# Cross-attention with residual, then top-two mixture-of-experts feed-forward layer

A Trainium2 kernel in raw Bass, and a series of changes to it. Each change is traced through the code, then its result is given.

The kernel handles 2048 tokens as `NB` = 16 blocks of `P` = 128. In and just after the attention turns PE forms scores, weighted values and output products, DVE takes the row maxima and second normalisation, and Pool scatters each normalised row twice into the DRAM tensor `x_rows`, grouped by expert. Then `NT` = 40 expert tiles pass through a pipeline with lags 0 to 3: SP loads a tile into `xg`, PE, ACT and DVE compute the feed-forward result into `yt`, and Pool scatters it into `y_rows`. The last `SUMMED` = 2 tiles are not scattered; PE adds them through one-hot matrices in `chosen_rows`, and DVE adds the rows that SP loads back into `ys`. Several buffers share storage, and explicit semaphores order writers, readers and reuse across engines.

## The inputs

The reference program's inputs, by name, type and shape:

~~~text
x: float32 [16, 128, 128]
ctx_2048: float32 [16, 128, 256]
mask_BxS2_fk1: float32 [16, 128]
g_xattn: float32 [1]
g_ffn: float32 [1]
L0_xattn_W_src: float32 [256, 256]
L0_xattn_b_src: float32 [256]
L0_xattn_W_tgt: float32 [128, 128]
L0_xattn_b_tgt: float32 [128]
L0_xattn_W_out: float32 [128, 256]
L0_xattn_b_out: float32 [128]
L0_ffn_w1: float32 [8, 352, 128]
L0_ffn_w2: float32 [8, 128, 352]
L0_ffn_w3: float32 [8, 352, 128]
L0_ffn_new_w1: float32 [1, 352, 128]
L0_ffn_new_w2: float32 [1, 128, 352]
L0_ffn_new_w3: float32 [1, 352, 128]
L0_ffn_gate_weight: float32 [8, 128]
L0_ffn_new_gate_weight: float32 [1, 128]
L0_ffn_gate_bias: float32 [1]
~~~

## The kernel

This version passes the check below. Parts that the changes do not touch are left out, as marked.

~~~python
from contextlib import ExitStack
import concourse.bass as bass
from concourse import mybir
ALU = mybir.AluOpType
ACT = mybir.ActivationFunctionType
AX = mybir.AxisListType
F32 = mybir.dt.float32
BF16 = mybir.dt.bfloat16
I32 = mybir.dt.int32
F32R = mybir.dt.float32r
P = 128
NB = 16
D = 128
FC = 2
H, HD = 8, 16
HP = 32
UN = 4
NG = NB // UN
GT = UN * P
NE, HID = 9, 352
CH = [0, 128, 224]
NC = len(CH)
KH_POOL, KH_DVE = 1, 2
HH, RH = H // 2, P // 2
NT = 2 * NB + NE - 1
TR, YR = 8, 16
PARTS = [slice(0, 4), slice(4, 8), slice(8, 12), slice(12, 14), slice(14, 16)]
RW = D + 2
SUMMED, BY_PE = 2, (1, 2, 3)
C_ID, C_WEIGHT = D, D + 1
CAP = NB * P + P
EARLY = (TR, TR)
TILES = EARLY + (NT - sum(EARLY),)
PACK, SHIFT = TR // 2, NE
NOWHERE = 1 << 20
SCALE = HD ** -0.5
MASKED = -1.0e30
LN_EPS = 1e-5
TOP_EPS = 1e-20
KNEE = 8.0
FLOOR = -88.72
STRETCH = 1024.0
SWITCH = 3
FIRST = {"ident": P, "head_rows": HH, "gates": 2, "b_key": 1, "b_qry": 1, "b_val": D}
CONSTS = {"mask_t": NB, "b_res": D, "rows_below": P, "experts": NE, "first_rows": NE, "first_ids": 2 * UN, "nowhere": 1, "gate_b": NE, "rows_of": P, "blocks": NB}
ROW_CONSTS = {"first_tiles": NE, "experts_upto": NE * NE, "tiles": NT, "digits": NT}
ROUNDER = 1.5 * 2.0 ** 23
NCTX, WARM = 3, 24
def build(nc, x, ctxT, mask, first, consts, row_consts, w_srcT, w_tgtT, w_outT, w13T, w2T, gateT, x_rows, y_rows, out):
    with ExitStack() as ctx:
        def sb(name, shape, dt=F32):
            return ctx.enter_context(nc.sbuf_tensor(name, shape, dt))
        def ps(name, shape):
            return ctx.enter_context(nc.psum_tensor(name, shape, F32))
        def sem(name):
            return ctx.enter_context(nc.semaphore(name))
# ... lines 57 to 66 left out
        w_tgt = sb("w_tgt", [P, D])
        w_out, w_outg = sb("w_out", [P, 2, D]), sb("w_outg", [P, 2, D])
        b_key, b_qry, b_val = part["b_key"], part["b_qry"], part["b_val"]
        b_res, b_resg, mask_t = part["b_res"], sb("b_resg", [P, D]), part["mask_t"]
        bias_b = sb("bias_b", [P, NB * P], BF16)
        share = sb("share", [P, P], BF16)
        minus_half, minus_one, spare = sb("minus_half", [P, UN]), sb("minus_one", [P, UN]), sb("spare", [P, 3 * D], BF16)
        xs = sb("xs", [P, NB, D])
        st1, mv1 = sb("st1", [P, NB, 6]), sb("mv1", [P, NB, 2])
        ve1, rs1 = sb("ve1", [P, NB]), sb("rs1", [P, NB])
        less1, off1 = sb("less1", [P, NB]), sb("off1", [P, NB])
        qT = sb("qT", [P, (NB + 1) * P])
        vals, factors = sb("vals", [P, NB, H, HD + 1]), sb("factors", [P, NB, HD + 1])
        v_cur = sb("v_cur", [P, UN, H, HP])
        less, probs = sb("less", [P, 2, H]), sb("probs", [P, 2, H, P])
# ... lines 82 to 86 left out
        GZ = UN * NE
# ... lines 88 to 97 left out
        slot_f, slot = sb("slot_f", [P, 2, UN]), sb("slot", [P, 2, 2, UN], I32)
        stage = sb("stage", [P, 2, 2, UN, RW])
        in_tiles, tile_count, tiles_of = sb("in_tiles", [1, NE]), sb("tile_count", [1, NE]), sb("tiles_of", [1, NE])
        upto, end, jump = sb("upto", [1, NE, NE]), sb("end", [1, NE]), sb("jump", [1, NE])
        reach, step_of, used = sb("reach", [1, NE + 1]), sb("step_of", [1, NE]), sb("used", [1, NE + 1])
        jumped, row_f, row_of = sb("jumped", [1, NT, NE]), sb("row_f", [1, NT]), sb("row_of", [1, NT], I32)
        passed, expert_f = sb("passed", [1, NT, NE]), sb("expert_f", [1, NT])
        digits, packed_f = sb("digits", [1, NT]), sb("packed_f", [1, NT // PACK])
        experts_packed = sb("experts_packed", [1, NT // PACK + 1], I32)
        pads = sb("pads", [P, NE, RW])
        ids_in = sb("ids_in", [P, YR], I32)
        xg, xg_high, xg_low, ids, zero = sb("xg", [P, TR, RW]), sb("xg_high", [P, 2, P], F32R), sb("xg_low", [P, 2, P], F32R), sb("ids", [P, YR], I32), sb("zero", [P, 1], I32)
        flat = [t[:].rearrange("p a h t -> p (a h t)") for t in (probs, probsT)]
        gated, hid = (flat[0][:, i * 2 * HID:(i + 1) * 2 * HID].rearrange("p (r h) -> p r h", r=2) for i in range(2))
        hidT = flat[1][:, 0:2 * NC * P].rearrange("p (r c t) -> p r c t", r=2, c=NC)
        yt = vals[:].rearrange("p b h d -> p (b h d)")[:, 0:YR * D].rearrange("p (r d) -> p r d", r=YR)
        kheads = sb("kheads", [P, HH, NB * P])
        ys = kheads[:].rearrange("p h t -> p (h t)")[:, 0:2 * NB * D].rearrange("p (b c d) -> p b c d", b=NB, c=2)
        chosen_rows = kheads[:].rearrange("p h t -> p (h t)")[:, 2 * NB * D:(2 + SUMMED) * NB * P].rearrange("p (s b t) -> p s b t", s=SUMMED, b=NB)
        token, apart = sb("token", [P, SUMMED]), sb("apart", [P, SUMMED, NB])
        w13_high, w13_low = sb("w13_high", [P, NE, 2, HID], F32R), sb("w13_low", [P, NE, 2, HID], F32R)
        with ExitStack() as projections:
            mask_b, ctx_r, xn1, xn1T, kT = (projections.enter_context(nc.sbuf_tensor(n, shape, F32)) for n, shape in (
                ("mask_b", [P, NB * P]), ("ctx_r", [P, NCTX, FC, GT]), ("xn1", [P, 2, UN, D]), ("xn1T", [P, 2, GT]), ("kT", [P, 2, GT])))
        w2 = sb("w2", [P, NE, NC, D])
        score_ps = ps("score_ps", [P, 2, H, P])
        pt_ps = ps("pt_ps", [P, 2, UN, P])
# ... lines 125 to 132 left out
        ld_ctx, ld_msk = [sem(f"ld_ctx{n}") for n in range(NG)], [sem(f"ld_msk{n}") for n in range(NG)]
        ld_w2, st_pad = sem("ld_w2"), sem("st_pad")
        ld_w13 = [sem(f"ld_w13_{n}") for n in range(NE // 3)]
        st_rows = [sem(f"st_rows{n}") for n in range(UN)]
        ld_tile = [sem(f"ld_tile{n}") for n in range(TR)]
        st_last = [sem(f"st_last{n}") for n in range(UN)]
        st_y = [sem(f"st_y{n}") for n in range(YR)]
        ld_y = [sem(f"ld_y{n}") for n in range(len(PARTS))]
        x2_stored, x2_back, st_out = sem("x2_stored"), sem("x2_back"), sem("st_out")
        dve_chain, act_chain, pool_set, table_chain = sem("dve_chain"), sem("act_chain"), sem("pool_set"), sem("table_chain")
        scaled_w = sem("scaled_w")
        stats1, var1, rstd1, ln1 = sem("stats1"), sem("var1"), sem("rstd1"), sem("ln1")
        scale1 = sem("scale1")
# ... lines 146 to 150 left out
        pt_a, pt_b, pt_copied, pv, o_copied = sem("pt_a"), sem("pt_b"), sem("pt_copied"), sem("pv"), sem("o_copied")
        o_turned, rdened, normed, ul_turned, ul_copied = (sem(n) for n in ("o_turned", "rdened", "normed", "ul_turned", "ul_copied"))
        o_mm, x2_done, eps_added, var2, rstd2, ln2 = (sem(n) for n in (
            "o_mm", "x2_done", "eps_added", "var2", "rstd2", "ln2"))
        lg_mm, lg_kept, lg_ready, sig_exp, route_chain = (sem(n) for n in (
            "lg_mm", "lg_kept", "lg_ready", "sig_exp", "route_chain"))
        spaced = sem("spaced")
        ids_cast, ids_copied, kept, w_high, w_low = sem("ids_cast"), sem("ids_copied"), sem("kept"), sem("w_high"), sem("w_low")
        pad_set, chosen, ranked, ranks_kept, weighed, label_set, rows_known, table_set = (sem(n) for n in (
            "pad_set", "chosen", "ranked", "ranks_kept", "weighed", "label_set", "rows_known", "table_set"))
        x_turned, x_high, x_low, h1_mm, h3_mm, silu_done, hid_done = (sem(n) for n in (
            "x_turned", "x_high", "x_low", "h1_mm", "h3_mm", "silu_done", "hid_done"))
        hid_turned, hid_copied, y_mm, y_done, y_added = (sem(n) for n in ("hid_turned", "hid_copied", "y_mm", "y_done", "y_added"))
        last_copied, st_zero, token_known, row_chosen, summed, last_out, last_added = sem("last_copied"), sem("st_zero"), sem("token_known"), sem("row_chosen"), sem("summed"), sem("last_out"), sem("last_added")
        block = ctx.enter_context(nc.Block())
        def turns(step):
            for k in range(NB + 1):
                step(k, k % UN, k // UN)
        def routed(k, r, at):
            group, rest = divmod(k - at, UN)
            return group if r == at % UN and 0 <= group < NG else None
        def on(k, lag):
            return 0 <= k - lag < NB
        def after(b, n):
            return b >= n
        def tile_turns(step, between):
            for k in range(NT + 3):
                step(k, k % TR, k // TR)
                between(k)
        def has(k, lag):
            return 0 <= k - lag < NT
        def sum_bank(u):
            return bank[(2, 3, 6, 7)[u]]
        def in_switch(k):
            return k == SWITCH
        def is_last(t):
            return t == NT - 1
        @block.sync
        def _(sp):
            def load_x(n):
                sp.dma_start(xs[:, n * UN:(n + 1) * UN, :], x[:, n * UN:(n + 1) * UN, :]).then_inc(ld_x[n], 16)
            def load_ctx(j):
                cols = slice(j * GT, (j + 1) * GT)
                sp.dma_start(ctx_r[:, j % NCTX, :, :], ctxT[:, :, cols]).then_inc(ld_ctx[j], 16)
            def load_mask(j):
                cols = slice(j * GT, (j + 1) * GT)
                sp.dma_start(mask_b[:, cols], mask[cols].partition_broadcast(P)).then_inc(ld_msk[j], 16)
            def load_w13(n):
                sp.dma_start(w13_low[:, 3 * n:3 * n + 3].bitcast(F32), w13T[3 * n:3 * n + 3].rearrange("e p a b -> p e a b")).then_inc(ld_w13[n], 16)
# ... lines 200 to 219 left out
            sp.dma_start(x_rows[0:NE * CAP].rearrange("(p n r) w -> p n (r w)", p=P, r=NE),
                         pads[:].rearrange("p r w -> p (r w)").unsqueeze(1).to_broadcast([P, CAP // P, NE * RW])).then_inc(st_pad, 16)
            sp.wait_ge(scores, 2 * UN + 1)
            sp.dma_start(w2[:], w2T.rearrange("e p a b -> p e a b")).then_inc(ld_w2, 16)
            sp.dma_start(y_rows.rearrange("(p n) d -> p n d", p=P), pads[:, 0:1, 0:D].to_broadcast([P, 2 * NB, D])).then_inc(st_zero, 16)
            out_tok = out.rearrange("b t d -> (b t) d").rearrange("(p n) d -> p n d", p=P)
            AHEAD = 4
            for n in range(len(EARLY)):
# ... lines 228 to 232 left out
                for p in range(UN):
                    sp.wait_ge(st_rows[p], (NG - len(EARLY) + n) * 32)
                for r in range(TR):
                    if n >= 1:
                        sp.wait_ge(ids_cast, (n - 1) * TR + r + 1)
                        sp.wait_ge(y_done, (n - 1) * TR + r + 1)
                    row = rows[r] if r < AHEAD else sp.value_load(row_of[0:1, n * TR + r:n * TR + r + 1], min_val=0, max_val=NE * CAP)
                    sp.dma_start(xg[:, r, :], x_rows[bass.ds(row, P), :]).then_inc(ld_tile[r], 16)
            sp.wait_ge(rows_known, len(TILES))
            for p in range(UN):
                sp.wait_ge(st_last[p], 32)
            for t in range(sum(EARLY), NT):
                sp.wait_ge(ids_cast, t + 1 - TR)
                sp.wait_ge(y_done, t + 1 - TR)
                row = sp.value_load(row_of[0:1, t:t + 1], min_val=0, max_val=NE * CAP)
                sp.dma_start(xg[:, t % TR, :], x_rows[bass.ds(row, P), :]).then_inc(ld_tile[t % TR], 16)
            sp.wait_ge(x2_stored, 16)
            sp.wait_ge(ln2, NB)
            sp.dma_start(xs[:], out_tok).then_inc(x2_back, 16)
            for place in range(YR):
                sp.wait_ge(st_y[place], len(range(place, NT - SUMMED, YR)) * 16)
            y_tok = y_rows.rearrange("(p n c) d -> p n c d", p=P, c=2)
            sp.wait_ge(x2_back, 16)
            for g, here in enumerate(PARTS):
                sp.dma_start(ys[:, here, :, :], y_tok[:, here, :, :]).then_inc(ld_y[g], 16)
            for g, here in enumerate(PARTS):
                sp.wait_ge(y_added, 2 * g + 2)
                sp.dma_start(out_tok[:, here, :], xs[:, here, :]).then_inc(st_out, 16)
            sp.wait_ge(st_out, 16 * len(PARTS))
        @block.scalar
        def _(act):
# ... lines 264 to 276 left out
            def high(e):
                act.wait_ge(ld_w13[e // 3], 16)
                nc.scalar.copy(w13_high[:, e], w13_low[:, e].bitcast(F32)).then_inc(w_high, 1)
            norm(0)
            def scale_out():
                act.wait_ge(ld_out, 16)
                nc.scalar.activation(tgates[:], gates[:], ACT.Tanh).then_inc(act_chain, 1)
                act.wait_ge(act_chain, 1)
                nc.scalar.activation(w_outg[:], w_out[:], ACT.Copy, scale=tgates[:, 0:1]).then_inc(scaled_w, 1)
            def scale_bias():
                act.wait_ge(ld_rest, 16)
                nc.scalar.activation(b_resg[:], b_res[:], ACT.Copy, scale=tgates[:, 0:1]).then_inc(scaled_w, 1)
            act.wait_ge(ld_first, 16)
            for j in range(NG):
# ... lines 291 to 339 left out
            def sigmoid_exps(g):
                act.wait_ge(lg_ready, g + 1)
                if g >= 1:
                    act.wait_ge(weighed, g)
                nc.scalar.activation(sigs[:], logits[:], ACT.Exp, scale=-1.0).then_inc(sig_exp, 1)
            def turned_back(k):
                act.wait_ge(ul_turned, k - 1)
                if k >= 4:
                    act.wait_ge(o_mm, min(k - 3, NB))
                low, high = 0 if on(k, 2) else 1, 2 if on(k, 3) else 1
                nc.scalar.copy(ulT[:, k % 2, low:high, :], ps_b[:, low * P:high * P].rearrange("p (a t) -> p a t", a=high - low)).then_inc(ul_copied, 1)
# ... lines 351 to 353 left out
            def tile(k, r, i):
                if has(k, 0) and not in_switch(k):
                    act.wait_ge(x_turned, k + 1)
                    if k >= 2:
                        act.wait_ge(h3_mm, k - 1)
                    nc.scalar.copy(xg_high[:, r % 2, :], bank[6][:, 0:P]).then_inc(x_high, 1)
                if has(k, 1):
                    t, q = k - 1, (r - 1) % 2
                    act.wait_ge(h1_mm, t + 1)
                    if t >= 2:
                        act.wait_ge(hid_done, t - 1)
                    nc.scalar.activation(gated[:, q, :], bank[q][:, 0:HID], ACT.Silu).then_inc(silu_done, 1)
                if k == SWITCH - 1:
                    turned_back(NB + 2)
                if has(k, 3) and not in_switch(k):
                    t, place = k - 3, (r - 3) % TR
                    turn = i if r >= 3 else i - 1
                    act.wait_ge(y_mm, t + 1)
                    if t >= YR:
                        act.wait_ge(st_y[t % YR], t // YR * 16)
                    nc.scalar.activation(yt[:, t % YR, :], bank[1 if is_last(t) else 5][:, 0:D], ACT.Copy, scale=xg[:, place, C_WEIGHT:C_WEIGHT + 1]).then_inc(y_done, 1)
                if has(k, 2) and not is_last(k - 2) and not in_switch(k):
                    t, q = k - 2, r % 2
                    act.wait_ge(hid_turned, t + 1)
                    if t >= 2:
                        act.wait_ge(y_mm, t - 1)
                    nc.scalar.copy(hidT[:, q, :, :], bank[4][:, 0:NC * P].rearrange("p (c t) -> p c t", c=NC)).then_inc(hid_copied, 1)
            def between(k):
                if k == SWITCH - 1:
                    nc.scalar.preload_act_table(ACT.Exp)
                    sigmoid_exps(NG - 1)
                    nc.scalar.preload_act_table(ACT.Silu)
            tile_turns(tile, between)
            for u in range(BY_PE[0]):
                act.wait_ge(summed, u + 1)
                nc.scalar.copy(chosen_rows[:, 0, u * UN:(u + 1) * UN, :], sum_bank(u).rearrange("p (b d) -> p b d", b=UN)).then_inc(last_out, 1)
        @block.gpsimd
        def _(pool):
            nc.gpsimd.memset(ones[:], 1.0).then_inc(ones_set, 1)
            nc.gpsimd.memset(minus_half[:], -0.5)
            nc.gpsimd.memset(minus_one[:], -1.0)
            nc.gpsimd.memset(share[:], 1.0 / RH)
            nc.gpsimd.memset(zero[:], 0)
            nc.gpsimd.memset(vals[:, :, :, HD:HD + 1], 1.0)
            nc.gpsimd.memset(pads[:], 0.0).then_inc(pad_set, 1)
            pool.wait_ge(pad_set, 1)
            nc.gpsimd.memset(v_cur[:], 0.0).then_inc(pool_set, 1)
            pool.wait_ge(pool_set, 1)
            def rstd(j):
                here = slice(j * UN, (j + 1) * UN)
                pool.wait_ge(var1, j + 1)
                nc.gpsimd.tensor_tensor(rs1[:, here], ve1[:, here], minus_half[:], ALU.pow).then_inc(scale1, 1)
                nc.gpsimd.tensor_tensor(less1[:, here], mv1[:, here, 0], minus_one[:], ALU.mult).then_inc(scale1, 1)
                pool.wait_ge(scale1, 2 * j + 2)
                nc.gpsimd.tensor_tensor(off1[:, here], less1[:, here], rs1[:, here], ALU.mult).then_inc(rstd1, 1)
            rstd(0)
            pool.wait_ge(ld_first, 16)
            pool.wait_ge(ld_rest, 16)
            nc.gpsimd.tensor_copy(pads[:, :, C_ID], part["nowhere"].to_broadcast([P, NE])).then_inc(pad_set, 1)
            rstd(1)
            pool.wait_ge(scaled_w, 2)
            for j in range(NG):
# ... lines 416 to 423 left out
                here = xs[:, j * UN:(j + 1) * UN, :]
                nc.gpsimd.tensor_tensor(here, here, b_resg[:].unsqueeze(1).to_broadcast([P, UN, D]), ALU.add).then_inc(res_done, 1)
            def step(k, r, i):
                if on(k, 0):
                    if after(k, UN):
                        pool.wait_ge(pv, k - UN + 1)
                    nc.gpsimd.tensor_tensor(v_cur[:, r, :, 0:HD + 1], vals[:, k, :, :], factors[:, k:k + 1, :].to_broadcast([P, H, HD + 1]), ALU.mult).then_inc(v_set, 1)
                if on(k, 3):
                    rstd2_of(k - 3)
# ... lines 433 to 440 left out
            def keep(b):
                par, place = b // UN % 2, b % UN
                pool.wait_ge(ln2, b + 1)
                nc.gpsimd.tensor_copy(stage[:, par, 1, place, 0:D], stage[:, par, 0, place, 0:D]).then_inc(kept, 1)
            def rstd2_of(b):
                q = b % 2
                pool.wait_ge(var2, b + 1)
                nc.gpsimd.tensor_scalar(ve2[:, q:q + 1], mv2[:, q, 1:2], LN_EPS, None, ALU.add).then_inc(eps_added, 1)
                pool.wait_ge(eps_added, b + 1)
                nc.gpsimd.tensor_tensor(rs2[:, q:q + 1], ve2[:, q:q + 1], minus_half[:, 0:1], ALU.pow).then_inc(rstd2, 1)
            spaces = [0]
            def space(n):
                if spaces[0]:
                    pool.wait_ge(spaced, spaces[0])
                nc.gpsimd.memset(spare[:, 0:n], 0.0).then_inc(spaced, 1)
                spaces[0] += 1
                pool.wait_ge(spaced, spaces[0])
            def short_space():
                third = spaces[0] % 3
                if spaces[0] >= 3:
                    pool.wait_ge(spaced, spaces[0] - 2)
                nc.gpsimd.memset(spare[:, third * D:(third + 1) * D], 0.0).then_inc(spaced, 1)
                spaces[0] += 1
            def scatter(g, p, copies=(0, 1)):
                par = g % 2
                pool.wait_ge(label_set, g + 1)
                if g == 0 and p == 0:
                    pool.wait_ge(st_pad, 2 * 16)
                pool.wait_ge(kept, g * UN + p + 1)
                for c in copies:
                    if g >= NG - 2:
                        space(3 * D)
                    pool.indirect_dma_start(x_rows[:, :], bass.IndirectOffsetOnAxis(ap=slot[:, par, c, p:p + 1], axis=0), stage[:, par, c, p, :], None,
                                            bounds_check=last_slot, oob_is_err=False).then_inc(st_rows[p] if g < NG - 1 else st_last[p], 16)
            pool.wait_ge(v_done, NG + 1)
            pool.wait_ge(q_done, NG + 1)
            pool.wait_ge(bias_set, 2)
            last_slot = pool.to_reg(NE * CAP - 1)
            turns(step)
            last_row = pool.to_reg(2 * NB * P - 1)
            def tile(k, r):
                s = k % YR
                pool.wait_ge(ids_cast, k + 1)
                if k >= YR:
                    pool.wait_ge(st_y[s], k // YR * 16)
                nc.gpsimd.tensor_tensor(ids[:, s:s + 1], ids_in[:, s:s + 1], zero[:], ALU.add).then_inc(ids_copied, 1)
                pool.wait_ge(ids_copied, k + 1)
                if k == 0:
                    pool.wait_ge(st_zero, 16)
                if k < 3 * TR:
                    short_space()
                pool.wait_ge(y_done, k + 1)
                pool.indirect_dma_start(y_rows[:, :], bass.IndirectOffsetOnAxis(ap=ids[:, s:s + 1], axis=0), yt[:, s, :], None,
                                        bounds_check=last_row, oob_is_err=False).then_inc(st_y[s], 16)
            rstd2_of(NB - 2)
            scatter(NG - 2, 0)
            keep(NB - 2)
            rstd2_of(NB - 1)
            scatter(NG - 2, 1)
            scatter(NG - 2, 2)
            keep(NB - 1)
            scatter(NG - 2, 3)
            for k in range(NT - SUMMED):
                tile(k, k % TR)
                if k == 1:
# ... lines 506 to 508 left out
            for u in range(BY_PE[0]):
                here = slice(u * UN, (u + 1) * UN)
                pool.wait_ge(last_out, u + 1)
                nc.gpsimd.tensor_tensor(xs[:, here, :], xs[:, here, :], chosen_rows[:, 0, here, :], ALU.add).then_inc(last_added, 1)
        @block.vector
        def _(dve):
            links = [0]
            def link(ins):
                links[0] += 1
                ins.then_inc(dve_chain, 1)
                dve.wait_ge(dve_chain, links[0])
# ... lines 520 to 533 left out
            def mask_bias(j):
                cols = slice(j * GT, (j + 1) * GT)
                nc.vector.tensor_scalar(bias_b[:, cols], mask_b[:, cols], 0.0, MASKED, ALU.is_equal, ALU.mult).then_inc(bias_set, 1)
# ... lines 537 to 547 left out
            def low(e):
                dve.wait_ge(w_high, e + 1)
                nc.vector.tensor_tensor(w13_low[:, e], w13_low[:, e].bitcast(F32), w13_high[:, e].bitcast(F32), ALU.subtract).then_inc(w_low, 1)
            def spread(j):
                dve.wait_ge(k_done, j + 2)
                for h in range(KH_POOL, KH_DVE):
                    last = nc.vector.tensor_scalar(kheads[:, h, j * GT:(j + 1) * GT], kT[:, j % 2, :], head_rows[:, h:h + 1], None, ALU.mult)
                last.then_inc(kh_dve, 1)
# ... lines 556 to 583 left out
            LINKS = {"clamp": 1, "keys": 4, "choose": 3, "weigh": 4, "place": 2}
            def route_link(g, stage_name, ins):
                route_links[stage_name] = route_links.get(stage_name, 0) + 1
                before = sum(n for name, n in LINKS.items() if list(LINKS).index(name) < list(LINKS).index(stage_name))
                ins.then_inc(route_chain, 1)
                dve.wait_ge(route_chain, g * sum(LINKS.values()) + before + route_links[stage_name])
# ... lines 590 to 595 left out
            def add_one(g):
                route_links.clear()
                dve.wait_ge(sig_exp, g + 1)
                route_link(g, "keys", nc.vector.tensor_scalar(sigs[:], sigs[:], 1.0, None, ALU.add))
                route_link(g, "keys", nc.vector.reciprocal(sigs[:], sigs[:]))
# ... lines 601 to 606 left out
            def make_keys(g):
                add_one(g)
                above_knee(g)
# ... lines 610 to 625 left out
            def choose(g):
                find_top(g)
                mark_top(g)
            def of_choices(v):
                return v.unsqueeze(1).to_broadcast([P, 2, GZ])
# ... lines 631 to 652 left out
            def label_rows(g):
                nc.vector.tensor_copy(slot[:, g % 2], slot_f[:]).then_inc(label_set, 1)
            def maxima(k, r, half):
                here = slice(half * UN, (half + 1) * UN)
                dve.wait_ge(scores, 2 * k + half + 1)
                nc.vector.tensor_reduce(less[:, r % 2, here], score_ps[:, r % 2, here, :], AX.X, ALU.max, negate=True).then_inc(lessened, 1)
# ... lines 659 to 667 left out
            def norm2(b):
                q, par, place = b % 2, b // UN % 2, b % UN
                dve.wait_ge(rstd2, b + 1)
                if b >= 2 * UN:
                    dve.wait_ge(st_rows[place], (b // UN - 1) * 32)
                nc.vector.scalar_tensor_tensor(stage[:, par, 0, place, 0:D], xs[:, b, :], mv2[:, q, 0:1], rs2[:, q:q + 1].to_broadcast([P, D]),
                                               ALU.subtract, ALU.mult).then_inc(ln2, 1)
            def logits_of(g):
                dve.wait_ge(lg_mm, g * UN + UN)
                nc.vector.tensor_tensor(z[:].rearrange("p (b e) -> p b e", b=UN), ps_b[:, 3 * P:3 * P + GZ].rearrange("p (b e) -> p b e", b=UN),
                                        gate_bb[:].unsqueeze(1).to_broadcast([P, UN, NE]), ALU.add).then_inc(lg_kept, 1)
            def keep_ranks(g):
                dve.wait_ge(ranked, g + 1)
                nc.vector.tensor_tensor(placed[:, g % 2], ps_b[:, 3 * P + GZ:3 * P + 2 * GZ + NE].rearrange("p (b e) -> p b e", e=NE),
                                        placed[:, (g + 1) % 2, UN:UN + 1, :].to_broadcast([P, UN + 1, NE]), ALU.add).then_inc(ranks_kept, 1)
# ... lines 683 to 728 left out
            def table_link(ins):
                table_links[0] += 1
                ins.then_inc(table_chain, 1)
                dve.wait_ge(table_chain, table_links[0])
            def table_span(n):
                return TILES[n], slice(0, TILES[n]), [1, TILES[n], NE]
            def table_counts(n):
                count_tiles(n)
                pass_tiles(n)
# ... lines 738 to 777 left out
            table_counts(1)
            def tokens_of_last():
                for t in range(NT - SUMMED, NT):
                    dve.wait_ge(ld_tile[t % TR], (t // TR + 1) * 16)
                nc.vector.tensor_scalar(token[:], xg[:, TR - SUMMED:TR, C_ID], 0.5, -0.25, ALU.mult, ALU.add).then_inc(token_known, 1)
                dve.wait_ge(token_known, 1)
                nc.vector.tensor_scalar(token[:], token[:], ROUNDER, ROUNDER, ALU.add, ALU.subtract).then_inc(token_known, 1)
                dve.wait_ge(token_known, 2)
                nc.vector.tensor_tensor(apart[:], token[:].unsqueeze(2).to_broadcast([P, SUMMED, NB]), part["blocks"].unsqueeze(1).to_broadcast([P, SUMMED, NB]),
                                        ALU.subtract).then_inc(token_known, 1)
                dve.wait_ge(token_known, 3)
            def choose_rows(u, n):
                here = slice(u * UN, (u + 1) * UN)
                nc.vector.tensor_tensor(chosen_rows[:, n, here], part["rows_of"].unsqueeze(1).to_broadcast([P, UN, P]),
                                        apart[:, n, here].unsqueeze(2).to_broadcast([P, UN, P]), ALU.is_equal).then_inc(row_chosen, 1)
            def cast_ids(t, place, turn):
                dve.wait_ge(ld_tile[place], turn * 16 + 16)
                if t >= YR:
                    dve.wait_ge(ids_copied, t + 1 - YR)
                nc.vector.tensor_copy(ids_in[:, t % YR:t % YR + 1], xg[:, place, C_ID:C_ID + 1]).then_inc(ids_cast, 1)
            def high_in_switch(k, r):
                dve.wait_ge(x_turned, k + 1)
                dve.wait_ge(h3_mm, k - 1)
                nc.vector.tensor_copy(xg_high[:, r % 2, :], bank[6][:, 0:P]).then_inc(x_high, 1)
            def result_in_switch(t):
                dve.wait_ge(y_mm, t + 1)
                nc.vector.tensor_scalar(yt[:, t, :], bank[5][:, 0:D], xg[:, t, C_WEIGHT:C_WEIGHT + 1], None, ALU.mult).then_inc(y_done, 1)
            def turned_in_switch(t):
                dve.wait_ge(hid_turned, t + 1)
                nc.vector.tensor_copy(hidT[:, t % 2, :, :], bank[4][:, 0:NC * P].rearrange("p (c t) -> p c t", c=NC)).then_inc(hid_copied, 1)
            def within(k):
                if k == SWITCH:
# ... lines 810 to 823 left out
            def tile(k, r, i):
                if in_switch(k):
                    high_in_switch(k, r)
                if has(k, 0):
                    dve.wait_ge(x_high, k + 1)
                    if k >= 2:
                        dve.wait_ge(h3_mm, k - 1)
                    nc.vector.tensor_tensor(xg_low[:, r % 2, :], bank[6][:, 0:P], xg_high[:, r % 2, :].bitcast(F32), ALU.subtract).then_inc(x_low, 1)
                within(k)
                if has(k, 1):
                    t, q = k - 1, (r - 1) % 2
                    dve.wait_ge(silu_done, t + 1)
                    dve.wait_ge(h3_mm, t + 1)
                    if t >= 2:
                        dve.wait_ge(hid_turned, t - 1)
                    nc.vector.tensor_tensor(hid[:, q, :], gated[:, q, :], bank[2 + q][:, 0:HID], ALU.mult).then_inc(hid_done, 1)
                if has(k, 3):
                    t, place = k - 3, (r - 3) % TR
                    turn = i if r >= 3 else i - 1
                    if t < NT - SUMMED:
                        cast_ids(t, place, turn)
                if is_last(k - 1):
                    tokens_of_last()
                    dve.wait_ge(hid_turned, NT)
                    dve.wait_ge(y_mm, NT - 2)
                    nc.vector.tensor_copy(hidT[:, (NT - 1) % 2, :, :], bank[0][:, 0:NC * P].rearrange("p (c t) -> p c t", c=NC)).then_inc(last_copied, 1)
            def between(k):
                if k == 0:
                    second(NB - 1)
# ... lines 853 to 871 left out
            for g, here in enumerate(PARTS):
                u = here.start // UN
                if u in BY_PE:
                    dve.wait_ge(summed, u + 1)
                    base = sum_bank(u)[:, here.start % UN * D:((here.stop - 1) % UN + 1) * D].rearrange("p (b d) -> p b d", d=D)
                else:
                    dve.wait_ge(last_added, u + 1)
                    base = xs[:, here, :]
                dve.wait_ge(ld_y[g], 16)
# ... lines 881 to 885 left out
        def _(pe):
# ... lines 887 to 899 left out
            def keys(j):
                pe.wait_ge(k_done, j + 1)
                for f in range(FC):
                    last = nc.tensor.matmul(bank[1], w_src[:, f, 0:D], ctx_r[:, j % NCTX, f, :], start=(f == 0), stop=(f == FC - 1))
                last.then_inc(k_mm, 1)
# ... lines 905 to 912 left out
            def queries_and_rest(j):
# ... lines 914 to 917 left out
                pe.wait_ge(q_done, j + 1)
                nc.tensor.matmul(bank[2], w_tgt[:], xn1T[:, r, :], start=True, stop=True).then_inc(q_mm, 1)
                pe.wait_ge(scaled_w, 1)
                pe.wait_ge(r_done, j + 1)
# ... lines 922 to 935 left out
            def score_products(k, r, pair, half):
                rows, heads = slice(half * RH, (half + 1) * RH), slice(2 * pair, 2 * pair + 2)
                nc.tensor.matmul(score_ps[:, r % 2, half * HH + 2 * pair:half * HH + 2 * pair + 2, :], qT[rows, k * P:(k + 1) * P],
                                 kheads[rows, heads, k * P:(k + 1) * P], start=(pair == 0), stop=False, tile_position=(half * RH, 0),
                                 skip_group_check=True)
            def score_bias(k, r, half):
                rows = slice(half * RH, (half + 1) * RH)
                nc.tensor.matmul(score_ps[:, r % 2, half * HH:(half + 1) * HH, :], share[rows, :],
                                 bias_b[rows, k * P:(k + 1) * P].unsqueeze(1).to_broadcast([RH, HH, P]),
                                 start=False, stop=True, tile_position=(half * RH, 0), skip_group_check=True).then_inc(scores, 1)
            def step(k, r, i):
                if k == 0:
# ... lines 948 to 976 left out
                if on(k, 1):
# ... lines 978 to 981 left out
                    for h in range(H):
                        pe.wait_ge(pt_copied, b * 2 + 1 + h // UN) if h % UN == 0 else None
                        row = HP * (h % UN)
                        last = nc.tensor.matmul(ps_a[row:row + HP, (h // UN) * P:(h // UN + 1) * P], v_cur[:, place, h, :], probsT[:, q, h, :],
# ... lines 986 to 998 left out
            def keep_busy(free_bank, times):
                for n in range(times):
                    nc.tensor.matmul(bank[free_bank], ones[:], ones[:].unsqueeze(1).to_broadcast([P, UN, P]), start=True, stop=True)
# ... lines 1002 to 1025 left out
            def gate_and_out(k):
                pe.wait_ge(ul_copied, k - 1)
                if on(k, 3):
                    at = 3 * P + (k - 3) % UN * NE
                    nc.tensor.matmul(ps_b[:, at:at + NE], ulT[:, k % 2, 1, :], gate_w[:], start=True, stop=True).then_inc(lg_mm, 1)
                if on(k, 2):
                    nc.tensor.matmul(ps_b[:, 2 * P:3 * P], ulT[:, k % 2, 0, :], w_outg[:, 1, :], start=True, stop=True).then_inc(o_mm, 1)
            pe.wait_ge(v_done, NG + 1)
            pe.wait_ge(k_done, NG + 1)
# ... lines 1035 to 1047 left out
            def unpack_next(i, n):
                if i * TR + n * PACK < NT:
                    pe.reg_load(late if n % 2 else early, experts_packed[0:1, bass.ds(i * 2 + n, 1)])
            def expert_of(t):
                if t not in unpacked:
                    pack = pe.snap(early if t % TR < PACK else late, min_val=0, max_val=SHIFT ** PACK - 1)
                    unpacked[t] = pe.snap(pack // SHIFT ** (t % PACK) % SHIFT)
                return unpacked[t]
            def hidden(dst, q, e, a):
                def of(w):
                    return w[:, bass.ds(e, 1), a, :].rearrange("p o h -> p (o h)")
# ... lines 1059 to 1062 left out
            def tile(k, r, i):
                if has(k, 0):
                    pe.wait_ge(ld_tile[r], i * 16 + 16)
                    if k >= 1:
                        pe.wait_ge(x_low, k)
                    nc.tensor.transpose(bank[6][:, 0:P], xg[:, r, 0:D], ident).then_inc(x_turned, 1)
                if in_switch(k):
                    gate_and_out(NB + 2)
                if has(k, 1):
                    t, q = k - 1, (r - 1) % 2
                    e = expert_of(k - 1)
                    pe.wait_ge(x_low, t + 1)
                    if t >= 2:
                        pe.wait_ge(hid_done, t - 1)
                    hidden(bank[q], q, e, 0).then_inc(h1_mm, 1)
                    hidden(bank[2 + q], q, e, 1).then_inc(h3_mm, 1)
                if has(k, 0):
                    if r % PACK == PACK - 1:
                        if r == TR - 1 and i < len(EARLY):
                            pe.wait_ge(table_set, i + 2)
                        unpack_next(i, r // PACK + 1)
                    expert_of(k)
                if k == SWITCH - 1:
                    turn_rows(NB + 2)
                if has(k, 3):
                    t3, q3 = k - 3, (r - 3) % 2
                    e3 = expert_of(k - 3)
                    into = bank[5]
                    if is_last(t3):
                        pe.wait_ge(last_copied, 1)
                        into = bank[1]
                    else:
                        pe.wait_ge(hid_copied, t3 + 1)
                        if t3 >= 1:
                            pe.wait_ge(y_done, t3)
                    for c in range(NC):
                        last = nc.tensor.matmul(into[:, 0:D], hidT[:, q3, c, :], w2[:, bass.ds(e3, 1), c, :].rearrange("p o d -> p (o d)"),
                                                start=(c == 0), stop=(c == NC - 1))
                    last.then_inc(y_mm, 1)
                if has(k, 2) and not is_last(k - 2):
                    t2, q2 = k - 2, r % 2
                    pe.wait_ge(hid_done, t2 + 1)
                    if t2 >= 1:
                        pe.wait_ge(hid_copied, t2)
                    for c, c0 in enumerate(CH):
                        last = nc.tensor.transpose(bank[4][:, c * P:(c + 1) * P], hid[:, q2, c0:c0 + P], ident)
                    last.then_inc(hid_turned, 1)
                if is_last(k - 1):
                    pe.wait_ge(hid_done, NT)
                    for c, c0 in enumerate(CH):
                        last = nc.tensor.transpose(bank[0][:, c * P:(c + 1) * P], hid[:, (NT - 1) % 2, c0:c0 + P], ident)
                    last.then_inc(hid_turned, 1)
            def between(k):
                if k == 0:
                    gate_and_out(NB + 1)
                if k == 5:
                    rank(NG - 1)
            tile_turns(tile, between)
            pe.wait_ge(ranks_kept, NG)
            pe.wait_ge(hid_done, NT)
            pe.wait_ge(y_done, NT)
            for u in range(NB // UN):
                if u == BY_PE[0]:
                    pe.wait_ge(x2_back, 16)
                pe.wait_ge(row_chosen, SUMMED * (u + 1))
                for b in range(UN):
                    here = sum_bank(u)[:, b * D:(b + 1) * D]
                    if u in BY_PE:
                        nc.tensor.matmul(here, ident, xs[:, u * UN + b, :], start=True, stop=False)
                    for n in range(SUMMED):
                        last = nc.tensor.matmul(here, chosen_rows[:, n, u * UN + b, :], yt[:, (NT - SUMMED + n) % YR, :], start=(n == 0 and u not in BY_PE), stop=(n == SUMMED - 1))
                last.then_inc(summed, 1)
def kernel(x, ctx_2048, mask_BxS2_fk1, g_xattn, g_ffn, L0_xattn_W_src, L0_xattn_b_src, L0_xattn_W_tgt, L0_xattn_b_tgt,
           L0_xattn_W_out, L0_xattn_b_out, L0_ffn_w1, L0_ffn_w2, L0_ffn_w3, L0_ffn_new_w1, L0_ffn_new_w2, L0_ffn_new_w3,
           L0_ffn_gate_weight, L0_ffn_new_gate_weight, L0_ffn_gate_bias):
    import numpy as np
    import concourse.bacc as bacc
    from concourse.bass_utils import run_bass_kernel_spmd
    def split(a):
        return a.reshape(-1, P, a.shape[1]).transpose(1, 0, 2)
    ew1 = np.concatenate([L0_ffn_w1, L0_ffn_new_w1], axis=0)
    ew2 = np.concatenate([L0_ffn_w2, L0_ffn_new_w2], axis=0)
# ... lines 1145 to 1148 left out
    parts = {
# ... lines 1150 to 1167 left out
        "digits": np.tile(float(SHIFT) ** np.arange(PACK), NT // PACK),
# ... lines 1169 to 1189 left out
    args = [nc.dram_tensor(k, v.shape, mybir.dt.from_np(v.dtype), kind="ExternalInput").ap() for k, v in arrays.items()]
    out = nc.dram_tensor("out_0", (NB, P, D), F32, kind="ExternalOutput").ap()
    x_rows = nc.dram_tensor("x_rows", (NE * CAP + P, RW), F32).ap()
    y_rows = nc.dram_tensor("y_rows", (2 * NB * P, D), F32).ap()
# ... lines 1194 to 1197 left out
~~~

## The check

Each version is built for the chip and then run in the instruction-level simulator with its race detector on. The run must end, and the outputs must be finite and agree with the reference within bounds. A version can fail by a data race (a PSUM bank conflict among them), a semaphore race, a deadlock, NaN or inf, wrong values, a read of memory that it has not written, or a refusal by the build. The simulator fills memory that was never written with NaN and refuses most reads of bytes that still belong to an earlier tile.

## Change 1, to the kernel above

~~~diff
--- before.py
+++ after.py
@@ -482,7 +482,7 @@
                 s = k % YR
                 pool.wait_ge(ids_cast, k + 1)
                 if k >= YR:
-                    pool.wait_ge(st_y[s], k // YR * 16)
+                    pool.wait_ge(st_y[r], (k // TR + 1 - YR // TR) * 16)
                 nc.gpsimd.tensor_tensor(ids[:, s:s + 1], ids_in[:, s:s + 1], zero[:], ALU.add).then_inc(ids_copied, 1)
                 pool.wait_ge(ids_copied, k + 1)
                 if k == 0:
~~~

In the gpsimd `tile`, the wait before `ids` is rewritten for `k >= YR` now names `st_y[r]` with a count from `k // TR`, in place of `st_y[s]` with `k // YR * 16`. Two things are to be checked: whether `st_y[r]` can reach each awaited count from stores already issued, and whether that wait covers the earlier store that reads `ids[:, s:s + 1]`.

Pool calls `tile(k, k % TR)` for `k` from 0 to 37, and each store still ends in `.then_inc(st_y[s], 16)` with `s = k % YR`. So `st_y[0]` is raised only by tiles 0, 16 and 32. For `k` 16 to 23 the new wait asks 16 of `st_y[0]` to `st_y[7]`, which tiles 0 to 7 supply. For `k` 24 to 31 it asks 32, which tiles 16 to 23 supply. At `k` = 32, `r` is 0 and the count is (4 + 1 - 2) * 16 = 48, while only 32 can have arrived.

For `k` 24 to 31 the place `s` is 8 to 15, read by tiles 8 to 15, which raise `st_y[8]` to `st_y[15]`. The wait names none of these and leans on later stores of the same queue. Those waits are met, so Pool goes on to 32.

There the missing 16 belongs to tile 32's own store, further down the same body. Pool waits for itself. SP also needs 48 on `st_y[0]`, and DVE needs `last_added`, which Pool adds only after the loop.

Verdict: it deadlocks.

Result: the version deadlocked.

~~~text
DeadlockException: Deadlock detected!
simulate(): machine quiescent with 6 timeline(s) still parked — deadlock:
  Core 0: PL waits for an instruction of its own.
  Core 0: PL is stuck at I-2195 (TensorTensor, kernel.py:486): st_y0 (Sem141) is 32 and must be >= 48. PL I-2198 (DMACopy, kernel.py:493) would add 16, but comes 2 instructions after this wait, on the same engine.
  Core 0: SP is stuck at I-729 (EventSemaphore, just after kernel.py:251): st_y0 (Sem141) is 32 and must be >= 48. PL I-2198 (DMACopy, kernel.py:493) would add 16, but comes 2 instructions after I-2195, where PL is stuck.
  Core 0: PE is stuck at I-6750 (EventSemaphore, just after kernel.py:1133): barrier_Pool_Activation_PE_DVE_SP_release (Sem97) is 0 and must be >= 1. PL I-6757 (EventSemaphore) would add 4, but comes 28 instructions after I-2195, where PL is stuck.
[cut]
~~~

## Change 2, to the kernel above

~~~diff
--- before.py
+++ after.py
@@ -70,7 +70,7 @@
         b_res, b_resg, mask_t = part["b_res"], sb("b_resg", [P, D]), part["mask_t"]
         bias_b = sb("bias_b", [P, NB * P], BF16)
         share = sb("share", [P, P], BF16)
-        minus_half, minus_one, spare = sb("minus_half", [P, UN]), sb("minus_one", [P, UN]), sb("spare", [P, 3 * D], BF16)
+        minus_half, minus_one = sb("minus_half", [P, UN]), sb("minus_one", [P, UN])
         xs = sb("xs", [P, NB, D])
         st1, mv1 = sb("st1", [P, NB, 6]), sb("mv1", [P, NB, 2])
         ve1, rs1 = sb("ve1", [P, NB]), sb("rs1", [P, NB])
@@ -161,7 +161,7 @@
         x_turned, x_high, x_low, h1_mm, h3_mm, silu_done, hid_done = (sem(n) for n in (
             "x_turned", "x_high", "x_low", "h1_mm", "h3_mm", "silu_done", "hid_done"))
         hid_turned, hid_copied, y_mm, y_done, y_added = (sem(n) for n in ("hid_turned", "hid_copied", "y_mm", "y_done", "y_added"))
-        last_copied, st_zero, token_known, row_chosen, summed, last_out, last_added = sem("last_copied"), sem("st_zero"), sem("token_known"), sem("row_chosen"), sem("summed"), sem("last_out"), sem("last_added")
+        last_copied, st_zero, token_known, row_chosen, summed, last_out, last_added, base_added = sem("last_copied"), sem("st_zero"), sem("token_known"), sem("row_chosen"), sem("summed"), sem("last_out"), sem("last_added"), sem("base_added")
         block = ctx.enter_context(nc.Block())
         def turns(step):
             for k in range(NB + 1):
@@ -448,19 +448,6 @@
                 nc.gpsimd.tensor_scalar(ve2[:, q:q + 1], mv2[:, q, 1:2], LN_EPS, None, ALU.add).then_inc(eps_added, 1)
                 pool.wait_ge(eps_added, b + 1)
                 nc.gpsimd.tensor_tensor(rs2[:, q:q + 1], ve2[:, q:q + 1], minus_half[:, 0:1], ALU.pow).then_inc(rstd2, 1)
-            spaces = [0]
-            def space(n):
-                if spaces[0]:
-                    pool.wait_ge(spaced, spaces[0])
-                nc.gpsimd.memset(spare[:, 0:n], 0.0).then_inc(spaced, 1)
-                spaces[0] += 1
-                pool.wait_ge(spaced, spaces[0])
-            def short_space():
-                third = spaces[0] % 3
-                if spaces[0] >= 3:
-                    pool.wait_ge(spaced, spaces[0] - 2)
-                nc.gpsimd.memset(spare[:, third * D:(third + 1) * D], 0.0).then_inc(spaced, 1)
-                spaces[0] += 1
             def scatter(g, p, copies=(0, 1)):
                 par = g % 2
                 pool.wait_ge(label_set, g + 1)
@@ -468,8 +455,6 @@
                     pool.wait_ge(st_pad, 2 * 16)
                 pool.wait_ge(kept, g * UN + p + 1)
                 for c in copies:
-                    if g >= NG - 2:
-                        space(3 * D)
                     pool.indirect_dma_start(x_rows[:, :], bass.IndirectOffsetOnAxis(ap=slot[:, par, c, p:p + 1], axis=0), stage[:, par, c, p, :], None,
                                             bounds_check=last_slot, oob_is_err=False).then_inc(st_rows[p] if g < NG - 1 else st_last[p], 16)
             pool.wait_ge(v_done, NG + 1)
@@ -487,8 +472,6 @@
                 pool.wait_ge(ids_copied, k + 1)
                 if k == 0:
                     pool.wait_ge(st_zero, 16)
-                if k < 3 * TR:
-                    short_space()
                 pool.wait_ge(y_done, k + 1)
                 pool.indirect_dma_start(y_rows[:, :], bass.IndirectOffsetOnAxis(ap=ids[:, s:s + 1], axis=0), yt[:, s, :], None,
                                         bounds_check=last_row, oob_is_err=False).then_inc(st_y[s], 16)
~~~

The change removes the `spare` buffer and the helpers `space` and `short_space` with their calls, keeps `spaced`, and allocates a semaphore `base_added`. Two things are to be checked: whether the remaining waits in `scatter` and `tile` order every write of `stage`, `slot`, `ids` and `yt` before the indirect DMA that reads it, and whether no remaining line uses a removed name.

In `scatter` the DMA reads `slot` and `stage`. DVE writes `slot` in `label_rows` and adds to `label_set`; `pool.wait_ge(label_set, g + 1)` stays. For block `b = g * UN + p`, `norm2` writes the D columns of copy 0 and adds to `ln2`. `keep` waits for `ln2` at `b + 1`, writes copy 1 and adds to `kept`; `pool.wait_ge(kept, g * UN + p + 1)` stays. In `tile`, the write of `ids` is awaited by `ids_copied` at `k + 1`, that of `yt` by `y_done` at `k + 1`, and reuse by `st_y[s]`. The deleted waits named only `spaced`, raised by memsets of `spare`, which no DMA reads. Each of these reads keeps a wait on its own writer. The last two columns of `stage` are written in lines left out, which the diff does not touch.

`spare` is printed at its allocation and in the two memsets, `spaces` only at its own line and inside the helpers. `space(3 * D)` is called in `scatter` and `short_space()` in `tile`. The diff deletes all of these together. `spaced` keeps its allocation, but no wait on it remains, so its count of 0 holds up nobody. `base_added` is neither raised nor awaited.

Verdict: it passes the check.

Result: the version passed the check.

## Change 3, to the kernel above

~~~diff
--- before.py
+++ after.py
@@ -136,7 +136,7 @@
         st_rows = [sem(f"st_rows{n}") for n in range(UN)]
         ld_tile = [sem(f"ld_tile{n}") for n in range(TR)]
         st_last = [sem(f"st_last{n}") for n in range(UN)]
-        st_y = [sem(f"st_y{n}") for n in range(YR)]
+        st_y = [sem(f"st_y{n}") for n in range(TR)]
         ld_y = [sem(f"ld_y{n}") for n in range(len(PARTS))]
         x2_stored, x2_back, st_out = sem("x2_stored"), sem("x2_back"), sem("st_out")
         dve_chain, act_chain, pool_set, table_chain = sem("dve_chain"), sem("act_chain"), sem("pool_set"), sem("table_chain")
@@ -249,8 +249,8 @@
             sp.wait_ge(x2_stored, 16)
             sp.wait_ge(ln2, NB)
             sp.dma_start(xs[:], out_tok).then_inc(x2_back, 16)
-            for place in range(YR):
-                sp.wait_ge(st_y[place], len(range(place, NT - SUMMED, YR)) * 16)
+            for r in range(TR):
+                sp.wait_ge(st_y[r], (NT // TR - (1 if r >= TR - SUMMED else 0)) * 16)
             y_tok = y_rows.rearrange("(p n c) d -> p n c d", p=P, c=2)
             sp.wait_ge(x2_back, 16)
             for g, here in enumerate(PARTS):
@@ -370,7 +370,7 @@
                     turn = i if r >= 3 else i - 1
                     act.wait_ge(y_mm, t + 1)
                     if t >= YR:
-                        act.wait_ge(st_y[t % YR], t // YR * 16)
+                        act.wait_ge(st_y[place], (turn + 1 - YR // TR) * 16)
                     nc.scalar.activation(yt[:, t % YR, :], bank[1 if is_last(t) else 5][:, 0:D], ACT.Copy, scale=xg[:, place, C_WEIGHT:C_WEIGHT + 1]).then_inc(y_done, 1)
                 if has(k, 2) and not is_last(k - 2) and not in_switch(k):
                     t, q = k - 2, r % 2
@@ -468,8 +468,6 @@
                     pool.wait_ge(st_pad, 2 * 16)
                 pool.wait_ge(kept, g * UN + p + 1)
                 for c in copies:
-                    if g >= NG - 2:
-                        space(3 * D)
                     pool.indirect_dma_start(x_rows[:, :], bass.IndirectOffsetOnAxis(ap=slot[:, par, c, p:p + 1], axis=0), stage[:, par, c, p, :], None,
                                             bounds_check=last_slot, oob_is_err=False).then_inc(st_rows[p] if g < NG - 1 else st_last[p], 16)
             pool.wait_ge(v_done, NG + 1)
@@ -482,7 +480,7 @@
                 s = k % YR
                 pool.wait_ge(ids_cast, k + 1)
                 if k >= YR:
-                    pool.wait_ge(st_y[s], k // YR * 16)
+                    pool.wait_ge(st_y[r], (k // TR + 1 - YR // TR) * 16)
                 nc.gpsimd.tensor_tensor(ids[:, s:s + 1], ids_in[:, s:s + 1], zero[:], ALU.add).then_inc(ids_copied, 1)
                 pool.wait_ge(ids_copied, k + 1)
                 if k == 0:
@@ -491,7 +489,7 @@
                     short_space()
                 pool.wait_ge(y_done, k + 1)
                 pool.indirect_dma_start(y_rows[:, :], bass.IndirectOffsetOnAxis(ap=ids[:, s:s + 1], axis=0), yt[:, s, :], None,
-                                        bounds_check=last_row, oob_is_err=False).then_inc(st_y[s], 16)
+                                        bounds_check=last_row, oob_is_err=False).then_inc(st_y[r], 16)
             rstd2_of(NB - 2)
             scatter(NG - 2, 0)
             keep(NB - 2)
~~~

The change cuts `st_y` to `TR` semaphores while `yt` and `ids` keep `YR` places, rewrites the `st_y` waits, and removes `space(3 * D)` from `scatter`. Two things are to be checked: whether an awaited `st_y` count proves that the store from `YR` tiles earlier has landed, and whether `kept` and `label_set` alone order the writes of `stage` and `slot` before each scatter.

Tile `k` now adds to `st_y[k % 8]`, so tiles 2 and 10 share `st_y[2]`, while `yt` keeps 16 places. Pool issues tile 10's store after waits on `ids_cast`, `ids_copied`, `spaced` and `y_done`, with none on `st_y`, because its `st_y` wait begins at `k >= YR`. Nothing makes tile 2's store land first. For `t` = 18, ACT overwrites `yt[:, 2, :]` with `place` 2 and `turn` 2, awaiting (2 + 1 - 2) * 16 = 16, while the two stores can raise the count to 32.

The Trainium skill's DMA page says that each of 16 engines adds 1 when its share lands, and that two transfers in flight can fill one count together. Eight engines finished with both stores make 16 while the other eight still owe tile 2. The wait can pass while `yt[:, 2, :]` is being read; Pool's wait before rewriting `ids` has the same gap.

In `scatter`, `label_set` follows DVE's write of `slot`, and `kept` follows `ln2` and Pool's copy, so the D columns of `stage` stay ordered without `space(3 * D)`. The shared count is the fault.

Verdict: it fails with a semaphore race.

Result: the version failed with a semaphore race.

~~~text
SemaphoreRace: Activation (I-1411) waits for semaphore $143 st_y2 >= 16, which can be met by Pool (I-1931) (incremented it to 16) and also by Pool (I-1987) (incremented it to 32): on hardware the wait may pass after either.
~~~

## Change 4, to the kernel above

~~~diff
--- before.py
+++ after.py
@@ -249,8 +249,8 @@
             sp.wait_ge(x2_stored, 16)
             sp.wait_ge(ln2, NB)
             sp.dma_start(xs[:], out_tok).then_inc(x2_back, 16)
-            for place in range(YR):
-                sp.wait_ge(st_y[place], len(range(place, NT - SUMMED, YR)) * 16)
+            for r in range(TR):
+                sp.wait_ge(st_y[r], (NT // TR - (1 if r >= TR - SUMMED else 0)) * 16)
             y_tok = y_rows.rearrange("(p n c) d -> p n c d", p=P, c=2)
             sp.wait_ge(x2_back, 16)
             for g, here in enumerate(PARTS):
~~~

Before the loads of `ys`, the sync engine now waits on `st_y[r]` for `r` in `range(TR)` with counts from `NT // TR`, instead of on all `YR` semaphores. Two things are to be checked: whether the stores that increment each `st_y[r]` bring it to the awaited count, and whether the waits cover every store into `y_rows` that those loads read.

`st_y` still holds `YR` = 16 semaphores, and the store of tile `k` adds 16 to `st_y[k % 16]`, for `k` from 0 to 37. `st_y[0]` is raised by tiles 0, 16 and 32, to 48. `st_y[1]` to `st_y[5]` also end at 48, and `st_y[6]` and `st_y[7]`, with two stores each, at 32. The new waits ask 5 * 16 = 80 of the first six and 4 * 16 = 64 of the other two. None of the eight counts can be reached.

The waits name only `st_y[0]` to `st_y[7]`. Tiles 8 to 15 and 24 to 31 raise `st_y[8]` to `st_y[15]`, so the waits name none of these sixteen stores into `y_rows`. This is never put to the test, because SP stops at `st_y[0]`, before any load of `ys`.

Pool's loop ends at tile 37, with `st_y[0]` at 48 of 80 and no later store to raise it. The loads behind the wait never issue, so `ld_y[0]` stays 0. DVE halts at `dve.wait_ge(ld_y[g], 16)` for `g` = 0, `y_added` does not rise, and no part of the final output is stored.

Verdict: it deadlocks.

Result: the version deadlocked.

~~~text
DeadlockException: Deadlock detected!
simulate(): machine quiescent with 7 timeline(s) still parked — deadlock:
  Core 0: SP is stuck at I-725 (EventSemaphore, just after kernel.py:251): st_y0 (Sem141) is 48 and must be >= 80. Everything found on this core that adds to it has run; PL I-2190 (DMACopy, kernel.py:493) is the last in program order.
  Core 0: DVE is stuck at I-3361 (TensorTensor, kernel.py:881): ld_y0 (Sem157) is 0 and must be >= 16. SP I-729 (DMACopy, kernel.py:257) would add 16, but comes 4 instructions after I-725, where SP is stuck.
  Core 0: PE is stuck at I-6742 (EventSemaphore, just after kernel.py:1133): barrier_Pool_Activation_PE_DVE_SP_release (Sem97) is 0 and must be >= 1. PL I-6749 (EventSemaphore) would add 4, but comes 1 instruction after I-6748, where PL is stuck.
[cut]
~~~

## Change 5, to the kernel above

~~~diff
--- before.py
+++ after.py
@@ -468,8 +468,6 @@
                     pool.wait_ge(st_pad, 2 * 16)
                 pool.wait_ge(kept, g * UN + p + 1)
                 for c in copies:
-                    if g >= NG - 2:
-                        space(3 * D)
                     pool.indirect_dma_start(x_rows[:, :], bass.IndirectOffsetOnAxis(ap=slot[:, par, c, p:p + 1], axis=0), stage[:, par, c, p, :], None,
                                             bounds_check=last_slot, oob_is_err=False).then_inc(st_rows[p] if g < NG - 1 else st_last[p], 16)
             pool.wait_ge(v_done, NG + 1)
@@ -842,8 +840,11 @@
                     turn = i if r >= 3 else i - 1
                     if t < NT - SUMMED:
                         cast_ids(t, place, turn)
+                if k == NT - 4:
+                    tokens_of_last()
+                if NT - 4 < k <= NT:
+                    choose_rows(k - NT + 3, 0)
                 if is_last(k - 1):
-                    tokens_of_last()
                     dve.wait_ge(hid_turned, NT)
                     dve.wait_ge(y_mm, NT - 2)
                     nc.vector.tensor_copy(hidT[:, (NT - 1) % 2, :, :], bank[0][:, 0:NC * P].rearrange("p (c t) -> p c t", c=NC)).then_inc(last_copied, 1)
~~~

The change removes `space(3 * D)` from `scatter`, runs `tokens_of_last` at `k == NT - 4`, and adds calls `choose_rows(k - NT + 3, 0)` on the four following turns. Two things are to be checked: whether each `row_chosen` count that PE awaits implies both `chosen_rows` slices for that `u` are written, and whether the loads `tokens_of_last` awaits can finish by that turn.

Turns 37 to 40 run `choose_rows(u, 0)` for `u` 0 to 3, each adding 1 to `row_chosen`. PE awaits `SUMMED * (u + 1)` and reads slices 0 and 1. The added calls for `u` 0 and 1 already make 2, with slice 1 of `u` = 0 unwritten, so the count proves too little. Those reads stand further on, behind `pe.wait_ge(y_done, NT)`.

Turn 36 awaits 80 on `ld_tile[6]` and `ld_tile[7]`. SP issues these loads once `ids_cast` and `y_done` reach 32, both raised in turn 34, so they can finish.

`chosen_rows` is a view of `kheads`. The starting kernel already fills all eight slices PE reads, and the diff removes no such call, so slice 0 is written twice. In turn 40 DVE issues the last product into `hid`, `cast_ids`, `choose_rows(3, 0)`, then awaits `hid_turned` at `NT`. That follows PE's `hid_done` wait and proves DVE work only through the product, covering `u` 0 to 2. The two writes for `u` = 3 are unordered. Their values are equal, so either order leaves the same bytes; the short count is not harmless.

Verdict: it fails with a data race.

Result: the version failed with a data race.

~~~text
RaceCondition: Single-core race (core 0)
WRITE(kheads) without proper synchronization with prior op WRITE(kheads) which is DVE instruction #492, but this WRITE is only synchronized with DVE instructions through #490.
Prior Instruction I-3309 : DVE TensorTensor out=[dt.float32@kheads_set+5632:[[8192, 128], [1, 512]]] in=[dt.float32@cst_set+308:[[452, 128], [0, 4], [1, 128]], dt.float32@apart_set+12:[[32, 128], [1, 4], [0, 128]]] op=AluOpType.is_equal  update:S[row_chosen]++1
Current Instruction I-3319 : DVE TensorTensor out=[dt.float32@kheads_set+5632:[[8192, 128], [1, 512]]] in=[dt.float32@cst_set+308:[[452, 128], [0, 4], [1, 128]], dt.float32@apart_set+12:[[32, 128], [1, 4], [0, 128]]] op=AluOpType.is_equal  update:S[row_chosen]++1
~~~
